# A change to a kernel

A Trainium2 kernel in raw Bass. Each change is traced through the code before it is run; then its result is given, and at the end why.

## The inputs

From the reference program:

~~~python
kernel_name = 'mk_flamingo_gated_d4_seqx_r8_6b1b33'
~~~

The reference program's inputs, by name, type and shape:

~~~text
x: float32 [4, 256, 256]
ctx_2048: float32 [4, 512, 256]
mask_BxS2_ik0: int32 [4, 512]
mask_BxS2_bk0: bool [4, 512]
g_xattn: float32 [4]
g_ffn: float32 [4]
L0_xattn_Wq: float32 [256, 256]
L0_xattn_bq: float32 [256]
L0_xattn_Wk: float32 [256, 256]
L0_xattn_bk: float32 [256]
L0_xattn_Wv: float32 [256, 256]
L0_xattn_bv: float32 [256]
L0_xattn_Wo: float32 [256, 256]
L0_xattn_bo: float32 [256]
L0_xattn_ln_gamma: float32 [256]
L0_xattn_ln_beta: float32 [256]
L0_xattn_residual_scale: float32 []
L0_ffn_gate_w: float32 [8, 256]
L0_ffn_w_gate: float32 [8, 256, 176]
L0_ffn_w_up: float32 [8, 256, 176]
L0_ffn_w_down: float32 [8, 176, 256]
L0_ffn_shgate_w: float32 [256]
L0_ffn_shw_gate: float32 [256, 352]
L0_ffn_shw_up: float32 [256, 352]
L0_ffn_shw_down: float32 [352, 256]
L1_ffn_router_w: float32 [256, 8]
L1_ffn_shared_gate: float32 [256, 256]
L1_ffn_shared_up: float32 [256, 256]
L1_ffn_shared_down: float32 [256, 256]
L1_ffn_w_gate: float32 [8, 256, 128]
L1_ffn_w_up: float32 [8, 256, 128]
L1_ffn_w_down: float32 [8, 128, 256]
L2_xattn_wq: float32 [256, 256]
L2_xattn_bq: float32 [256]
L2_xattn_wkv: float32 [512, 256]
L2_xattn_bkv: float32 [512]
L2_xattn_wp: float32 [256, 256]
L2_xattn_bp: float32 [256]
L2_ffn_up_weight: float32 [1024, 256]
L2_ffn_down_weight: float32 [256, 1024]
L2_ffn_up_scale: float32 [1024]
L2_ffn_down_scale: float32 [256]
L2_ffn_output_scale: float32 [1]
L3_xattn_context_lens: int32 [1]
L3_xattn_Wq: float32 [256, 256]
L3_xattn_bq: float32 [256]
L3_xattn_gq: float32 [256]
L3_xattn_Wk: float32 [256, 256]
L3_xattn_bk: float32 [256]
L3_xattn_gk: float32 [256]
L3_xattn_Wv: float32 [256, 256]
L3_xattn_bv: float32 [256]
L3_xattn_Wk_img: float32 [256, 256]
L3_xattn_bk_img: float32 [256]
L3_xattn_gk_img: float32 [256]
L3_xattn_Wv_img: float32 [256, 256]
L3_xattn_bv_img: float32 [256]
L3_xattn_Wo: float32 [256, 256]
L3_xattn_bo: float32 [256]
L3_ffn_gate_w: float32 [16, 256]
L3_ffn_w1: float32 [16, 352, 256]
L3_ffn_w2: float32 [16, 256, 176]
L3_ffn_shared_w1: float32 [704, 256]
L3_ffn_shared_w2: float32 [256, 352]
~~~

## The kernel

This version passes the check below. Parts that the changes do not touch are left out, as marked.

~~~python
from contextlib import ExitStack
import numpy as np
import concourse.bass as bass
from concourse import mybir
F32 = mybir.dt.float32
F32R = mybir.dt.float32r
I32 = mybir.dt.int32
U8 = mybir.dt.uint8
ACT = mybir.ActivationFunctionType
ALU = mybir.AluOpType
AX = mybir.AxisListType
P = 128
D = 256
KC = D // P
B = 4
S = 256
M = 512
T = B * S // P
QT = S // P
KT = M // P
NH = 16
HD = D // NH
NP = NH // 2
G = NH // 4
VW = HD + 1
IMG = 257
HALF = 512
SCALE = 1.0 / HD ** 0.5
EXP50P = float(np.exp(np.float64(50.0)))
EXP50N = float(np.exp(np.float64(-50.0)))
FAR = -float(2.0 ** 100)
MAGIC = 12582912.0
LN_EPS = 1e-5
RMS_EPS = 1e-6
FFN = [dict(E=8, K=2, H=176, HS=352), dict(E=8, K=2, H=128, HS=256), None,
       dict(E=16, K=6, H=176, HS=352)]
UNITS = [f["E"] * f["H"] + f["HS"] if f else 1024 for f in FFN]
TILES = [-(-u // P) for u in UNITS]
ROUTED = [0, 1, 3]
BG, BU, BS, BD, BW = 0, D, 2 * D, 2 * D + P, 3 * D + P
SU, SD, SS, SW = 0, D, 2 * D, 2 * D + 1
WQ, WK, WV, WO, WKI, WVI = range(6)
MATS = {0: 4, 2: 2, 3: 6}
BIAS = {(0, WQ): 0, (0, WK): 1, (0, WV): 2, (0, WO): 3, (2, WK): 4, (2, WV): 5,
        (3, WQ): 6, (3, WK): 7, (3, WV): 8, (3, WO): 9, (3, WKI): 10, (3, WVI): 11}
NB = len(BIAS) // 2
R3_KI, R3_K, R3_Q, R3_MIX = range(4)
ACC_DONE = {2: 2 * T, 3: 3 * T}
UNITS_OF_BATCH = 2 * NH
PARTS = 2 * G
def stage_steps(s, peak):
    a, r, d = s < B, peak and 1 <= s <= B, s >= 2
    plan = [(a, ("kv", s, 0)), (a, ("xt", s)), (r, ("neg", s - 1)), (a, ("kv", s, 1)), (a, ("kn", s, 0)),
            (a, ("st", s, 0)), (r, ("re", s - 1)), (d, ("dt", s - 2, 0)), (a, ("tk", s, 0)),
            (d, ("dt", s - 2, 1)), (a, ("kn", s, 1)), (a, ("st", s, 1)), (a, ("q", s)), (a, ("tk", s, 1)),
            (a, ("kn", s, 4)), (a, ("kn", s, 5)), (a, ("st", s, 4)), (a, ("st", s, 5)),
            (a, ("kv", s, 2)), (d, ("ot", s - 2)), (a, ("tq", s)), (a, ("kn", s, 2)), (a, ("st", s, 2)),
            (a, ("kv", s, 3)), (a, ("tk", s, 2)), (d, ("wo", s - 2)), (a, ("kn", s, 3)), (a, ("st", s, 3)),
            (s + 1 < B, ("ln", s + 1)), (a, ("tk", s, 3))]
    return [st for there, st in plan if there]
COST = {"kv": 2.0, "xt": 0.8, "neg": 0.5, "re": 3.5, "kn": 0.3, "st": 0.6, "tk": 1.7, "q": 1.5, "dt": 1.0,
        "ot": 0.8, "tq": 3.5, "ln": 0.8, "wo": 1.2, "mx": 1.25}
def head_steps(c):
    steps = []
    for u in range(UNITS_OF_BATCH):
        steps.append(("sc", c, u))
        if u % 4 == 2 and u >= 4:
            steps.append(("wg", c, u // 4 - 1))
        if u % 8 == 3 and u >= 8:
            steps.append(("ev", c, u // 8 - 1))
    return steps + [("wg", c, PARTS - 1), ("ev", c, G - 1)]
def order(peak):
    steps = [("ln", 0)]
    for s in range(B + 2):
        stage = stage_steps(s, peak)
        if peak and s < B:
            stage += [("mx", s, h) for h in range(NH)]
        heads = head_steps(s - 1) if 0 <= s - 1 < B else []
        lead = 0
        if heads:
            lead = stage.index(("re", s - 1)) + 1 if peak else 0
        steps += stage[:lead]
        whole = sum(COST[st[0]] for st in stage[lead:])
        so_far, n = 0.0, 0
        for st in stage[lead:]:
            steps.append(st)
            so_far += COST[st[0]]
            upto = min(len(heads), int(len(heads) * so_far / whole))
            steps += heads[n:upto]
            n = upto
        steps += heads[n:]
    return steps
def uses(st):
    if st[0] == "tk":
        return [("k", st[1], st[2], h) for h in range(2)]
    return [(st[0], st[1], qt, h) for qt in range(QT) for h in range(2)]
def rings(blk, peak):
    turn, exchange = {}, {}
    for st in order(peak):
        if st[0] in ("tk", "tq", "re"):
            for n, u in enumerate(uses(st)):
                ring = exchange if n % 2 else turn
                ring[u] = len(ring)
        elif st[0] == "dt":
            for part in range(2 if blk == 3 else 1):
                exchange[("dt", st[1], st[2], part)] = len(exchange)
        elif st[0] in ("xt", "ot", "wo"):
            exchange[st] = len(exchange)
    return turn, exchange
PROJ = {0: 0, 1: 1, 4: 2, 5: 3, 2: 4, 3: 5}
PROJ_USE = {0: 0, 1: 1, 4: 2, 5: 2, 2: 3, 3: 4}
PROJ_BANKS = (5, 2, 3)
def flamingo(nc, a, out):
    first = -(-nc.sbuf_base // 64) * 64
    top = [0]
    def at(name, offset, shape, dt=F32):
        return nc.alloc_sbuf_tensor_at(name, shape, dt, offset=first + offset)
    def size(shape, dt=F32):
        return int(np.prod(shape[1:])) * (1 if dt == U8 else 4)
    def sb(name, shape, dt=F32):
        offset = top[0]
        top[0] += -(-size(shape, dt) // 32) * 32
        assert first + top[0] <= nc.sbuf_usable_end, name
        return at(name, offset, shape, dt)
    def region(nbytes):
        offset = top[0]
        top[0] += nbytes
        return offset
    x = sb("x", [P, T, D])
    ctx_hi = sb("ctx_hi", [P, KC, B * M], F32R)
    ctx_lo = sb("ctx_lo", [P, KC, B * M], F32R)
    KREG = region(32768)
    kst = [at(f"keys{i}", KREG + i * 16384, [P, NP, M], F32R) for i in range(2)]
    ff_xh = at("ff_xh", KREG, [P, KC, B * S], F32R)
    ff_xl = at("ff_xl", KREG + 8192, [P, KC, B * S], F32R)
    ff_xn = at("ff_xn", KREG + 16384, [P, T, D])
    cn_raw = at("cn_raw", KREG + 24576, [P, 2, KT, D])
    mask_u8 = at("mask_u8", KREG, [P, B, M], U8)
    mask_row = at("mask_row", KREG + 2048, [P, M], F32R)
    QREG = region(32768)
    qst = [at(f"queries{i}", QREG + i * 16384, [P, 2, NP, S], F32R) for i in range(2)]
    ff_s = at("ff_s", QREG, [P, 2, HALF])
    ff_h = at("ff_h", QREG + 4096, [P, 2, HALF])
    ff_hh = at("ff_hh", QREG + 8192, [P, 2, HALF], F32R)
    ff_hl = at("ff_hl", QREG + 12288, [P, 2, HALF], F32R)
    cn_hi = at("cn_hi", QREG, [P, 2, KT, D], F32R)
    cn_lo = at("cn_lo", QREG + 8192, [P, 2, KT, D], F32R)
    VS = NH * VW + 16
    values = sb("values", [P, 2, 5, VS])
    PREG = region(24576)
    probs = at("probs", PREG, [P, 3, 4, 2 * S])
    ff_raw = at("ff_raw", PREG, [P, 2, BW])
    ff_wh = at("ff_wh", PREG + 2 * BW * 4, [P, 2, BW], F32R)
    ff_wl = at("ff_wl", PREG + 4 * BW * 4, [P, 2, 3 * D], F32R)
    pn = at("pn", KREG + 8192, [P, 2, M])
    pt_hi = at("pt_hi", KREG + 12288, [P, 2, KT, P], F32R)
    pt_lo = at("pt_lo", KREG + 16384, [P, 2, KT, P], F32R)
    ct_raw = at("ct_raw", PREG, [P, B, KC, M])
    bias_raw = at("bias_raw", PREG + 16384, [P, NB, D])
    w_hi = sb("w_hi", [P, 6, KC, D], F32R)
    WL = region(12288)
    w_lo = at("w_lo", WL, [P, 6, KC, D], F32R)
    w_raw = at("w_raw", WL, [P, 6, KC, D])
    w2_nat = at("w2_nat", WL + 4 * 2048, [P, 2, KC, D])
    w2_spread = at("w2_spread", WL, [P, 2, D])
    SREG = region(12288)
    stk = at("stack_k", SREG, [P, NH, 64], F32R)
    stq = at("stack_q", SREG + 4096, [P, 2, NH, 64], F32R)
    combine_t = at("combine_t", SREG, [P, B * S], F32R)
    rt = SREG + 4096
    rt_l = at("rt_l", rt, [P, T, 16])
    rt_w = at("rt_w", rt + 512, [P, T, 24])
    rt_o = at("rt_o", rt + 1280, [P, T, 24])
    rt_8 = at("rt_8", rt + 2048, [P, T, 8])
    rt_s = at("rt_s", rt + 2304, [P, 4, T])
    rt_c = at("rt_c", rt + 2432, [P, T, 18])
    gate_raw = at("gate_raw", rt + 3008, [P, KC, 16])
    gate_hi = at("gate_hi", rt + 3136, [P, KC, 16], F32R)
    gate_lo = at("gate_lo", rt + 3264, [P, KC, 16], F32R)
    o_t = sb("o_t", [P, G, 2 * S])
    kn = sb("kn", [P, 2, D])
    bias = sb("bias", [P, NB, D], F32R)
    rows = sb("rows", [P, 4, D])
    xn = sb("xn", [P, QT, D])
    xt_hi = sb("xt_hi", [P, KC, S], F32R)
    xt_lo = sb("xt_lo", [P, KC, S], F32R)
    o_n = sb("o_n", [P, QT, D])
    ot_hi, ot_lo = xt_hi, xt_lo
    o_tmp = sb("o_tmp", [P, D])
    consts = sb("consts", [P, 12])
    is_img, text_at, not_img = (consts[:, 4 * i:4 * i + 4] for i in range(3))
    ones = sb("ones", [P, 2 * P], F32R)
    zeros = ones[:, P:2 * P]
    ident_r = sb("ident_r", [P, P], F32R)
    ident = ident_r[:, :].bitcast(F32)
    ident_raw = at("ident_raw", KREG, [P, P])
    w2_diag = at("w2_diag", KREG + 4096, [P, 4, P])
    negmax = sb("negmax", [P, 2, QT, NH, 2])
    g_all = sb("g_all", [P, 8])
    stat = sb("stat", [P, 8, 6])
    mv = sb("mv", [P, T, 2])
    ve = sb("ve", [P, T])
    rstd = sb("rstd", [P, T])
    half_neg = sb("half_neg", [P, T])
    rms = sb("rms", [P, 3, 6])
    small = sb("small", [P, 64])
    aug0 = sb("aug0", [P, B * KT])
    aug3 = sb("aug3", [P, KT, 5])
    keep3 = sb("keep3", [P, KT])
    mask_i = sb("mask_i", [P, B * KT], I32)
    lens_i = sb("lens_i", [P, 1], I32)
    fscale = sb("fscale", [P, 2])
    scal = sb("scal", [P, 3])
    res_scale = scal[:, 0:1]
    psum_cm = nc.psum_tensor("psum", [P, 8, 512], F32)
    ctx = ExitStack()
    psum = ctx.enter_context(psum_cm)
    sems = {}
    def sem(name):
        if name not in sems:
            sems[name] = ctx.enter_context(nc.semaphore(name))
        return sems[name]
    def attention_events(kind, blk):
        peak = blk != 0
        turn, exchange = rings(blk, peak)
        return {"xn_done": B, "b_full": len(exchange), "b_done": len(exchange), "b_hi": 0 if blk == 2 else 2 * B,
                "pj_full": 5 * B, "kq_hi": 6 * B, "kq_st": 6 * B, "v_done": KT * B,
                "t_full": len(turn), "t_act": len(turn),
                "st_full": UNITS_OF_BATCH * B, "p_exp": UNITS_OF_BATCH * B, "p_done": 0 if peak else PARTS * B,
                "mx_full": QT * NH * B if peak else 0, "mx_done": QT * NH * B if peak else 0,
                "neg_done": B if peak else 0, "o_full": PARTS * B, "o_done": G * B,
                "on_done": QT * B if peak else 0, "ss_done": 6 * B if blk == 3 else 0,
                "kn_done": {0: 0, 2: 2 * B, 3: 6 * B}[blk],
                "pw": {0: 2 * B, 2: B, 3: 7 * B}[blk]}[kind]
    counted = {}
    def before_attention(kind, blk):
        if (kind, blk) not in counted:
            counted[kind, blk] = sum(attention_events(kind, g) for g in (0, 2, 3) if g < blk)
        return counted[kind, blk]
    ATTENTION_EVENTS = (
        "xn_done b_full b_hi b_done pj_full kq_hi kq_st ss_done kn_done v_done t_full t_act "
        "st_full p_exp p_done mx_full mx_done o_full o_done neg_done on_done pw_in pw_out").split()
    FF_EVENTS = (
        "f_xn f_xt f_hi f_lo f_rt f_cb f_ct f_cth f_ctd f_pin f_pout f_gf f_sd f_uf f_td f_cf f_hm f_hh "
        "f_hr f_dd f_w1h f_w1r f_w2h f_w2r f_acc f_gh f_gl f_re f_ree").split()
    MEMORY_EVENTS = ("c_xn c_xt c_hi c_lo c_cnh c_cnl c_sf c_mx c_pn c_tf c_th c_tl c_pv c_x c_pin c_pout "
                     "c_mr q_int q_t q_tc q_diag q_sp").split()
    LOADS = ([f"d_x{b}" for b in range(B)] + [f"d_ct{b}" for b in range(B)] + [f"d_w0{m}" for m in range(4)] +
             [f"d_w3{m}" for m in range(6)] +
             ("d_small d_bias d_w2 d_w2n d_rows0 d_rows2 d_rows3 d_rows3a d_gate d_mask1 d_down d_ff0 d_ff1 "
              "d_cn0 d_cn1 d_out").split())
    START = ("v_init ct_l0 ones_done beta_used bp_used z_done g_tanh ct_h ct_l w0_h w0_l bias_h bias_l w2_l "
             "w3_l aug_done").split()
    CHAINS = ["dve", "pool"]
    for name in ATTENTION_EVENTS + FF_EVENTS + MEMORY_EVENTS + LOADS + START + CHAINS:
        sem(name)
    chain = {"dve": 0, "pool": 0}
    def wait(eng, kind, n):
        if isinstance(n, int) and n <= 0:
            return
        eng.wait_ge(sems[kind], n)
    def link(eng, name, ins):
        chain[name] += 1
        ins.then_inc(sems[name], 1)
        eng.wait_ge(sems[name], chain[name])
    def then(ins, kind):
        ins.then_inc(sems[kind], 1)
    def passes(eng, dst, lhs, rhs, start=True, stop=True, groups=KC):
        pairs = [(i, j) for i in range(len(lhs)) for j in range(len(rhs)) if i + j < 2]
        n = 0
        for k in range(groups):
            for i, j in pairs:
                last = eng.matmul(dst, lhs[i](k), rhs[j](k), start=start and n == 0,
                                  stop=stop and n == groups * len(pairs) - 1, skip_group_check=True)
                n += 1
        return last
    def attention(blk):
        peak = blk != 0
        steps = order(peak)
        turn, exchange = rings(blk, peak)
        hi_steps = [e for e in sorted(exchange, key=exchange.get)
                    if e[0] == "xt" or e[0] == "ot"]
        two = blk == 3
        def w(eng, kind, n):
            if n > 0:
                eng.wait_ge(sems[kind], n + before_attention("pw" if kind[:2] == "pw" else kind, blk))
        def proj(b, i):
            return 6 * b + PROJ[i]
        def through_kn(i):
            return blk == 3 or (blk == 2 and i >= 4)
        def place(b, i):
            bank = PROJ_BANKS[(5 * b + PROJ_USE[i]) % 3]
            half = D if i == 5 else 0
            return psum[:, bank, half:half + D]
        def full(b, i):
            return 5 * b + PROJ_USE[i] + 1
        def wait_proj_free(eng, b, i):
            if peak and b:
                w(eng, "mx_done", QT * NH * b)
            use = 5 * b + PROJ_USE[i] - 3
# ... lines 301 to 310 left out
        def kn_count(b, i):
            return proj(b, i) + 1 if blk == 3 else 2 * b + (i - 4) + 1
        def parts(mat):
            p = [lambda c: w_hi[:, mat, c, :], lambda c: w_lo[:, mat, c, :]]
            return p[:1] if blk == 2 and mat in (WQ, WO) else p
        def add_bias(eng, dst, mat, m=P, stop=True):
            i = BIAS[(blk, mat)]
            s = i // NB * 64
            return eng.matmul(dst, ones[s:s + 64, 0:m], bias[s:s + 64, i % NB, :], start=False,
                              stop=stop, skip_group_check=True)
        def xslice(hi, lo, q):
            return [lambda c: hi[:, c, q * P:(q + 1) * P], lambda c: lo[:, c, q * P:(q + 1) * P]]
        def ctx_cols(b, lo_, hi_):
            return [lambda c: ctx_hi[:, c, b * M + lo_:b * M + hi_],
                    lambda c: ctx_lo[:, c, b * M + lo_:b * M + hi_]]
        def src_of(b, i):
            n = proj(b, i)
            return kn[:, n % 2, :] if through_kn(i) else place(b, i)
        def stack_of(i):
            return stk[:, :, :] if i < 4 else stq[:, i - 4]
        def put_turned(eng, copy, u, src, kind):
            pairs, cols = slice(4 * u[3], 4 * u[3] + 4), slice(u[2] * P, (u[2] + 1) * P)
            src = src.rearrange("p (j c) -> p j c", c=P)
            if u[0] == "k":
                ins = copy(eng, kst[u[1] % 2][:, pairs, cols], src)
            else:
                for half in range(2):
                    rows_ = slice(64 * half, 64 * half + 64)
                    ins = copy(eng, qst[u[1] % 2][rows_, half, pairs, cols], src[rows_])
            then(ins, kind)
        def pe(eng):
            def project(mats, dst, mm_lhs):
                for mat, m in mats:
                    last = passes(eng, dst[0:m], mm_lhs(m), parts(mat), stop=False)
                    if (blk, mat) in BIAS:
                        last = add_bias(eng, dst[0:m], mat, m)
                return last
            def kv(b, kt):
                if b == 0 and kt == 0:
                    if blk == 0:
# ... lines 351 to 369 left out
                then(project(mats[WV], psum[:, bank, D:2 * D], lhs), "pj_full")
            def xt(st):
                b = st[1]
                w(eng, "xn_done", b + 1)
                w(eng, "b_done", exchange[st])
                for c in range(KC):
                    for qt in range(QT):
                        last = eng.transpose(psum[:, 7, c * S + qt * P:c * S + (qt + 1) * P],
                                             xn[:, qt, c * P:(c + 1) * P], ident)
                then(last, "b_full")
            def q(b):
                if blk == 0 and b == 0:
                    eng.wait_ge(sems["w0_l"], 3)
                if blk == 2 and b == 0:
                    eng.wait_ge(sems["q_tc"], 2)
                w(eng, "b_done", exchange[("xt", b)] + 1)
                wait_proj_free(eng, b, 4)
                for qt in range(QT):
# ... lines 388 to 392 left out
            def turn_stacks(st):
                if st[0] == "tk":
                    w(eng, "kq_st", proj(st[1], st[2]) + 1)
                elif st[0] == "tq":
                    w(eng, "kq_st", proj(st[1], 5) + 1)
                else:
                    w(eng, "neg_done", st[1] + 1)
                for n, use in enumerate(uses(st)):
# ... lines 401 to 411 left out
                    then(last, "b_full" if n % 2 else "t_full")
            def dt(b, qt):
                w(eng, "o_done", G * (b + 1))
                for part in range(2 if two else 1):
                    w(eng, "b_done", exchange[("dt", b, qt, part)])
                    for g in range(G):
                        last = eng.transpose(psum[:, 7, g * P:(g + 1) * P],
                                             o_t[:, g, part * S + qt * P:part * S + (qt + 1) * P], ident)
                    then(last, "b_full")
            def ot(st):
                w(eng, "b_done", exchange[st])
                if peak:
                    w(eng, "on_done", QT * (st[1] + 1))
                for c in range(KC):
                    for qt in range(QT):
                        last = eng.transpose(psum[:, 7, c * S + qt * P:c * S + (qt + 1) * P],
                                             o_n[:, qt, c * P:(c + 1) * P], ident)
                then(last, "b_full")
            def wo(st):
                if blk == 0 and st[1] == 0:
                    eng.wait_ge(sems["w0_l"], 4)
                w(eng, "b_done", exchange[st])
                for qt in range(QT):
                    lhs = xslice(ot_hi, ot_lo, qt)
                    dst = psum[:, 7, qt * S:(qt + 1) * S]
                    last = passes(eng, dst, lhs[:1] if blk == 2 else lhs, parts(WO),
                                  stop=blk == 2)
                    if blk != 2:
                        last = add_bias(eng, dst, WO)
                then(last, "b_full")
            def wait_turned(kind, b, h):
                for ring, done, half in ((turn, "t_act", 0), (exchange, "b_done", 1)):
                    if half == h // (NH // 2):
                        last = max(ring[(kind, b, QT - 1, half)], ring[("k", b, KT - 1, half)])
                        w(eng, done, last + 1)
            def scores(c, u):
                n = UNITS_OF_BATCH * c + u
                if u in (0, UNITS_OF_BATCH // 2):
                    wait_turned("re" if peak else "tq", c, u // 2)
                w(eng, "p_exp", n - 1)
                part, j = divmod(u, 4)
# ... lines 453 to 460 left out
            def maxima(b, h):
                if h == 0:
                    w(eng, "kn_done" if blk == 3 else "kq_st", 6 * (b + 1))
                if h in (0, NH // 2):
                    wait_turned("tq", b, h)
                for qt in range(QT):
                    n = QT * (NH * b + h) + qt
                    w(eng, "mx_done", n - 2)
                    last = eng.matmul(psum[:, PROJ_BANKS[n % 3], :],
                                      qst[b % 2][:, h % 2, h // 2, qt * P:(qt + 1) * P],
                                      kst[b % 2][:, h // 2, :], start=True, stop=True)
                    then(last, "mx_full")
            def weigh(c, part):
                g, half = divmod(part, 2)
                n = PARTS * c + part
                if half == 0:
                    w(eng, "o_done", G * c + g)
                if peak:
                    w(eng, "p_exp", 4 * (n + 1))
                else:
# ... lines 481 to 498 left out
            for st in steps:
                if st[0] == "kv":
                    kv(st[1], st[2])
                elif st[0] == "xt":
                    xt(st)
                elif st[0] == "q":
                    q(st[1])
                elif st[0] in ("tk", "tq", "re"):
                    turn_stacks(st)
                elif st[0] == "dt":
                    dt(st[1], st[2])
                elif st[0] == "ot":
                    ot(st)
                elif st[0] == "wo":
                    wo(st)
                elif st[0] == "sc":
                    scores(st[1], st[2])
                elif st[0] == "mx":
                    maxima(st[1], st[2])
                elif st[0] == "wg":
                    weigh(st[1], st[2])
        def act(eng):
# ... lines 521 to 524 left out
            def square(b, i):
                n = proj(b, i)
                w(eng, "kq_st", n - 1)
                w(eng, "pj_full", full(b, i))
                ins = eng.activation(kn[:, n % 2, :], place(b, i), ACT.Square,
                                     accum_out=rms[:, 0, n % 6:n % 6 + 1])
                then(ins, "ss_done")
            def kv(b, kt):
                if two:
                    square(b, kt)
# ... lines 535 to 537 left out
                def put(slot, scale=1.0):
                    dst = values[:, b % 2, slot, 0:NH * VW].rearrange("p (h c) -> p h c", c=VW)
                    return eng.activation(dst[:, :, 0:HD], src, ACT.Copy, scale=scale)
# ... lines 541 to 545 left out
            def stack(b, i):
# ... lines 547 to 556 left out
                else:
                    if b:
                        w(eng, "b_full", exchange[("re" if peak else "tq", b - 1, i - 4, 1)] + 1)
                    places = slice(0, 2)
                dst = stack_of(i).rearrange("p h (s c) -> p h s c", c=HD)[:, :, places, :]
                src = src_of(b, i).rearrange("p (h one c) -> p h one c", one=1, c=HD)
                then(eng.activation(dst, src.to_broadcast([P, NH, 2, HD]), ACT.Copy), "kq_hi")
            def exponentials(c, u):
                n = UNITS_OF_BATCH * c + u
                w(eng, "st_full", n + 1)
                if u % 4 == 0:
                    w(eng, "o_full", n // 4 - 2)
                then(eng.activation(probs[:, n // 4 % 3, u % 4, :], psum[:, n % 2, :], ACT.Exp, scale=SCALE),
                     "p_exp")
            def evacuate(c, g):
                w(eng, "o_full", PARTS * c + 2 * (g + 1))
                if g == 0:
                    w(eng, "b_full", exchange[("dt", c - 1, QT - 1, int(two))] + 1 if c else 0)
                wd = 2 * S if two else S
                then(eng.activation(o_t[:, g, 0:wd], psum[:, 4, 0:wd], ACT.Copy), "o_done")
            for st in steps:
                if st[0] == "kv":
                    kv(st[1], st[2])
                elif st[0] == "q" and two:
                    for qt in range(QT):
                        square(st[1], 4 + qt)
                elif st[0] == "st":
                    stack(st[1], st[2])
                elif st[0] in ("tk", "tq", "re"):
                    for use in uses(st)[::2]:
                        w(eng, "t_full", turn[use] + 1)
                        put_turned(eng, lambda e, dst, src: e.activation(dst, src, ACT.Copy), use,
                                   psum[:, 6, :], "t_act")
                elif st in hi_steps and blk != 2:
                    w(eng, "b_full", exchange[st] + 1)
                    dst = xt_hi if st[0] == "xt" else ot_hi
                    then(eng.activation(dst[:, :, :].rearrange("p c t -> p (c t)"), psum[:, 7, :],
                                        ACT.Copy), "b_hi")
# ... lines 595 to 598 left out
        def pool_root(eng, n, src, dst, width, times=None):
            w(eng, "pw_in", n + 1)
            ins = eng.tensor_tensor(dst, src, half_neg[:, 0:width], ALU.pow)
            if times is not None:
                link(eng, "pool", ins)
                ins = eng.tensor_tensor(dst, dst, times, ALU.mult)
            then(ins, "pw_out")
        def pool(eng):
            n = 0
            for st in steps:
                if st[0] == "ln":
                    pool_root(eng, n, ve[:, 0:QT], rstd[:, 0:QT], QT)
                    n += 1
                elif two and st[0] == "kv":
                    i = PROJ[st[2]]
                    pool_root(eng, n, rms[:, 1, i:i + 1], rms[:, 2, i:i + 1], 1, keep3[:, st[2]:st[2] + 1])
                    n += 1
                elif two and st[0] == "q":
                    for qt in range(QT):
                        i = PROJ[4 + qt]
                        pool_root(eng, n, rms[:, 1, i:i + 1], rms[:, 2, i:i + 1], 1)
                        n += 1
                elif blk == 0 and st[0] == "wo":
                    pool_root(eng, n, ve[:, 2:2 + QT], rstd[:, 2:2 + QT], QT)
                    n += 1
        def dve(eng):
            roots = [0]
            root_of = {}
            def dl(ins):
                link(eng, "dve", ins)
            def ask_root(ins, key):
                then(ins, "pw_in")
                root_of[key] = roots[0]
                roots[0] += 1
            def quantize(src, qt, slot):
                sc = small[:, slot:slot + 1]
                inv = small[:, slot + 1:slot + 2]
                dl(eng.tensor_reduce(sc, src, AX.X, ALU.max, apply_absolute_value=True))
                dl(eng.tensor_scalar(sc, sc, 1.0 / 127.0, 1e-8, ALU.mult, ALU.max))
                dl(eng.reciprocal(inv, sc))
                dl(eng.tensor_scalar(src, src, inv, MAGIC, ALU.mult, ALU.add))
                return eng.tensor_scalar(src, src, -MAGIC, 127.0, ALU.add, ALU.min)
            def ln(b):
                if blk == 0 and b:
                    eng.wait_ge(sems[f"d_x{b}"], 16)
                if b:
                    w(eng, "b_full", exchange[("xt", b - 1)] + 1)
                for qt in range(QT):
                    last = eng.bn_stats(stat[:, qt, :], x[:, QT * b + qt, :])
# ... lines 648 to 650 left out
                dl(last)
                ask_root(eng.tensor_scalar(ve[:, 0:QT], mv[:, 0:QT, 1], LN_EPS, None, ALU.add), ("ln", b))
                w(eng, "pw_out", root_of[("ln", b)] + 1)
                for qt in range(QT):
                    ins = eng.tensor_scalar(xn[:, qt, :], x[:, QT * b + qt, :], mv[:, qt, 0:1],
# ... lines 656 to 660 left out
            def mean_square(n):
                w(eng, "ss_done", n + 1)
                ask_root(eng.tensor_scalar(rms[:, 1, n % 6:n % 6 + 1], rms[:, 0, n % 6:n % 6 + 1],
                                           1.0 / D, RMS_EPS, ALU.mult, ALU.add), n)
            def kn_step(b, i):
                n = proj(b, i)
                w(eng, "kq_hi", n - 1)
                dst = kn[:, n % 2, :]
                if two:
                    if i < 4:
# ... lines 671 to 684 left out
            def stack(b, i):
# ... lines 686 to 695 left out
                if i < 4 and blk != 2:
# ... lines 697 to 699 left out
                    eng.tensor_copy(st_[:, :, at_:at_ + wd],
                                    cols.rearrange("p (one c) -> p one c", one=1).to_broadcast([P, NH, wd]))
                if i >= 4 and peak:
                    eng.memset(st_[:, :, 48:52].bitcast(F32), 0.0)
                lane = st_.rearrange("p h (s c) -> p h s c", c=HD)
                at_lo = 1 if i < 4 else 2
                then(eng.tensor_tensor(lane[:, :, at_lo, :],
                                       src_of(b, i).rearrange("p (h c) -> p h c", c=HD),
                                       lane[:, :, 0, :].bitcast(F32), ALU.subtract), "kq_st")
            def neg(b):
                w(eng, "mx_done", QT * NH * (b + 1))
                wd = 2 if two else 1
                for part in range(2):
# ... lines 713 to 722 left out
                    else:
                        then(ins, "neg_done")
            def dt(b, qt):
                inv = small[:, 32:48]
                o = o_n[:, qt, :].rearrange("p (h c) -> p h c", c=HD)
                for part in range(2 if two else 1):
                    e = exchange[("dt", b, qt, part)]
                    w(eng, "b_full", e + 1)
                    got = psum[:, 7, :].rearrange("p (h c) -> p h c", c=32)
# ... lines 732 to 747 left out
            def exchange_lo(st):
                e = exchange[st]
                hi, lo = (xt_hi, xt_lo) if st[0] == "xt" else (ot_hi, ot_lo)
                flat = lambda t: t[:, :, :].rearrange("p c t -> p (c t)")
                if blk == 2:
                    w(eng, "b_full", e + 1)
                    ins = eng.tensor_scalar(flat(hi), psum[:, 7, :], -127.0, None, ALU.max)
                else:
                    w(eng, "b_hi", hi_steps.index(st) + 1)
                    ins = eng.tensor_tensor(flat(lo), psum[:, 7, :], flat(hi).bitcast(F32), ALU.subtract)
                then(ins, "b_done")
            def wo(st):
                b, e = st[1], exchange[st]
                w(eng, "b_full", e + 1)
# ... lines 762 to 779 left out
                if blk == 0:
# ... lines 781 to 787 left out
                    ask_root(eng.tensor_scalar(ve[:, 2:2 + QT], mv[:, 2:2 + QT, 1], LN_EPS, None, ALU.add),
                             ("wo", b))
                    w(eng, "pw_out", root_of[("wo", b)] + 1)
                    for qt in range(QT):
                        ins = eng.tensor_scalar(o_n[:, qt, :], o_n[:, qt, :], mv[:, 2 + qt, 0:1],
# ... lines 793 to 806 left out
            def clip(c, part):
                n = PARTS * c + part
                w(eng, "p_exp", 4 * (n + 1))
                pr = probs[:, n % 3, :, :].rearrange("p j c -> p (j c)")
                then(eng.tensor_scalar(pr, pr, EXP50N, EXP50P, ALU.max, ALU.min), "p_done")
            def maxima(b, h):
                for qt in range(QT):
                    n = QT * (NH * b + h) + qt
                    w(eng, "mx_full", n + 1)
                    bank = psum[:, PROJ_BANKS[n % 3], :]
                    dst = negmax[:, b % 2, qt, h, :]
                    if two:
                        eng.tensor_reduce(dst[:, 0:1], bank[:, 0:IMG], AX.X, ALU.max, negate=True)
                        ins = eng.tensor_reduce(dst[:, 1:2], bank[:, IMG:M], AX.X, ALU.max, negate=True)
                    else:
                        ins = eng.tensor_reduce(dst[:, 0:1], bank, AX.X, ALU.max, negate=True)
                    then(ins, "mx_done")
# ... lines 824 to 833 left out
            for st in steps:
                if st[0] == "ln":
                    ln(st[1])
                elif st[0] == "kv" and two:
                    mean_square(proj(st[1], st[2]))
                elif st[0] == "q" and two:
                    for qt in range(QT):
                        mean_square(proj(st[1], 4 + qt))
                elif st[0] == "kn" and through_kn(st[2]):
                    kn_step(st[1], st[2])
                elif st[0] == "st":
                    stack(st[1], st[2])
                elif st[0] == "neg":
                    neg(st[1])
                elif st[0] in ("tk", "tq", "re"):
                    for use in uses(st)[1::2]:
                        w(eng, "b_full", exchange[use] + 1)
                        put_turned(eng, lambda e, dst, src: e.tensor_copy(dst, src), use, psum[:, 7, :],
                                   "b_done")
                elif st[0] in ("xt", "ot"):
                    exchange_lo(st)
                elif st[0] == "dt":
                    dt(st[1], st[2])
                elif st[0] == "wo":
                    wo(st)
                elif st[0] == "sc" and not peak and st[2] % 4 == 3:
                    clip(st[1], st[2] // 4)
                elif st[0] == "mx":
                    maxima(st[1], st[2])
        return pe, act, pool, dve
# ... lines 864 to 883 left out
    def feed_forward(f):
        sign = f == 2
        tiles = TILES[f]
        N = 2 * tiles
        E = 0 if sign else FFN[f]["E"]
        K = 0 if sign else FFN[f]["K"]
        EL = E + 2 if f == 0 else E
        EC = E + 1
        def before(kind):
            return sum(counts(g, kind) for g in range(f))
        def w(eng, kind, n):
            if isinstance(n, int) and before(kind) + n <= 0:
                return
            eng.wait_ge(sems[kind], n + before(kind))
        def w_tile(eng, slot, j):
            eng.wait_ge(sems[f"d_ff{slot}"], (j + (before(f"f_d{slot}") + 1)) * 16)
        def over_tiles(eng, step):
            pairs = (tiles - 1) // 2
            with eng.Fori(0, pairs) as i:
                step(i * 2 + 1, 1, i)
                step(i * 2 + 2, 0, i + 1)
            if tiles % 2 == 0:
                step(tiles - 1, 1, tiles // 2 - 1)
        def acc(t):
            return psum[:, t // 2, t % 2 * D:(t % 2 + 1) * D]
        def wcols(base, c0, slot):
            return lambda c: base[:, slot, c0 + c * P:c0 + (c + 1) * P]
        def tokens(hf):
            return [lambda c: ff_xh[:, c, hf * HALF:(hf + 1) * HALF],
                    lambda c: ff_xl[:, c, hf * HALF:(hf + 1) * HALF]]
        def pe(eng):
            def gate(n, slot, hf):
                w(eng, "f_hm" if sign else "f_sd", n - 1)
                lhs = [wcols(ff_wh, BG, slot)] + ([] if sign else [wcols(ff_wl, BG, slot)])
                then(passes(eng, psum[:, 4 + hf, :], lhs, tokens(hf)), "f_gf")
            def up(n, slot, hf):
                w(eng, "f_td", n)
                lhs = [wcols(ff_wh, BU, slot), wcols(ff_wl, BU, slot)]
                then(passes(eng, psum[:, 6, :], lhs, tokens(hf)), "f_uf")
            def spread(n, slot, hf):
                w(eng, "f_hm", n)
                then(eng.matmul(psum[:, 7, :], ff_wh[0:64, slot, BS:BS + P],
                                combine_t[0:64, hf * HALF:(hf + 1) * HALF], start=True, stop=True), "f_cf")
# ... lines 927 to 940 left out
            def clear_sums():
                for bank in range(4):
                    eng.matmul(psum[:, bank, :], zeros, ff_xh[:, 0, 0:HALF], start=True, stop=False,
                               skip_group_check=True)
# ... lines 945 to 980 left out
            def step(tile, slot, j):
                for hf in range(2):
                    n = tile * 2 + hf
                    if hf == 0:
                        w(eng, "f_w1h" if sign else "f_w1r", tile + 1)
                    gate(n, slot, hf)
                    down(n - 2, tile - 1, 1 - slot, hf)
                    if not sign:
                        up(n, slot, hf)
                        spread(n, slot, hf)
# ... lines 991 to 993 left out
        def act(eng):
            def half_hi(n, hf):
                w(eng, "f_hm", n + 1)
                w(eng, "f_dd", n - 1)
                then(eng.activation(ff_hh[:, hf, :], ff_h[:, hf, :], ACT.Copy), "f_hh")
            def split_up(tile, slot, j):
                w_tile(eng, slot, j)
                if sign:
                    w(eng, "f_hm", tile * 2 - 2)
                    w(eng, "f_gf", tile * 2 - 2)
                    eng.activation(fscale[:, slot:slot + 1], ff_raw[:, slot, SS:SS + 1], ACT.Copy)
                    ins = eng.activation(ff_wh[:, slot, SU:SU + D], ff_raw[:, slot, SU:SU + D], ACT.Sign)
                else:
                    w(eng, "f_cf", tile * 2 - 2)
                    ins = eng.activation(ff_wh[:, slot, 0:BD], ff_raw[:, slot, 0:BD], ACT.Copy)
                then(ins, "f_w1h")
            def split_down(tile, slot):
                w(eng, "f_dd", tile * 2 - 2)
                c0 = SD if sign else BD
                then(eng.activation(ff_wh[:, slot, c0:c0 + D], ff_raw[:, slot, c0:c0 + D],
                                    ACT.Sign if sign else ACT.Copy), "f_w2h")
            def silu(n, hf):
                w(eng, "f_gf", n + 1)
                w(eng, "f_hm", n - 1)
                then(eng.activation(ff_s[:, hf, :], psum[:, 4 + hf, :], ACT.Silu), "f_sd")
            split_up(0, 0, 0)
            split_down(0, 0)
            for i in range(4):
# ... lines 1022 to 1025 left out
                if i == 1 and not sign:
                    eng.wait_ge(sems["d_gate"], 16 * (ROUTED.index(f) + 1))
                    then(eng.activation(gate_hi[:, :, :], gate_raw[:, :, :], ACT.Copy), "f_gh")
            if tiles > 1:
# ... lines 1030 to 1044 left out
            def step(tile, slot, j, more=True):
                for hf in range(2):
                    n = tile * 2 + hf
                    if not sign:
                        silu(n, hf)
                    if more and hf == 0:
                        split_up(tile + 1, 1 - slot, j + slot)
                    half_hi(n - 1, 1 - hf)
                    if more and hf == 1:
                        split_down(tile + 1, 1 - slot)
# ... lines 1055 to 1076 left out
            def lo(tile, slot):
                w(eng, "f_w1h", tile + 1)
                then(eng.tensor_tensor(ff_wl[:, slot, 0:2 * D], ff_raw[:, slot, 0:2 * D],
                                       ff_wh[:, slot, 0:2 * D].bitcast(F32), ALU.subtract), "f_w1r")
                w(eng, "f_w2h", tile + 1)
                then(eng.tensor_tensor(ff_wl[:, slot, 2 * D:3 * D], ff_raw[:, slot, BD:BD + D],
                                       ff_wh[:, slot, BD:BD + D].bitcast(F32), ALU.subtract), "f_w2r")
# ... lines 1084 to 1088 left out
            def dl(ins):
                link(eng, "dve", ins)
# ... lines 1091 to 1119 left out
            def gated(n, hf):
                w(eng, "f_sd", n + 1)
                w(eng, "f_uf", n + 1)
                then(eng.tensor_tensor(ff_s[:, hf, :], ff_s[:, hf, :], psum[:, 6, :], ALU.mult), "f_td")
            def weighted(n, hf):
                w(eng, "f_cf", n + 1)
                w(eng, "f_td", n + 1)
                w(eng, "f_hh", n - 1)
                then(eng.tensor_tensor(ff_h[:, hf, :], ff_s[:, hf, :], psum[:, 7, :], ALU.mult), "f_hm")
            def relu(n, hf, tile, slot):
                w(eng, "f_gf", n + 1)
                if hf == 0:
                    w(eng, "f_w1h", tile + 1)
                w(eng, "f_hr", n - 1)
                then(eng.tensor_scalar(ff_h[:, hf, :], psum[:, 4 + hf, :], fscale[:, slot:slot + 1], 0.0,
                                       ALU.mult, ALU.max), "f_hm")
            def half_lo(n, hf):
                w(eng, "f_hh", n + 1)
                then(eng.tensor_tensor(ff_hl[:, hf, :], ff_h[:, hf, :], ff_hh[:, hf, :].bitcast(F32),
                                       ALU.subtract), "f_hr")
# ... lines 1140 to 1183 left out
            def step(tile, slot, j):
                for hf in range(2):
                    n = tile * 2 + hf
                    if sign:
                        relu(n, hf, tile, slot)
                        half_lo(n - 1, 1 - hf)
                    else:
                        gated(n, hf)
                        half_lo(n - 1, 1 - hf)
                        weighted(n, hf)
# ... lines 1194 to 1208 left out
            def load(tile, slot, j):
                w(eng, free, tile - 1)
                eng.dma_start(ff_raw[:, slot, 0:width], blocks[bass.ds(tile, 1), :, :].rearrange(
                    "one p c -> p (one c)")).then_inc(sems[f"d_ff{slot}"], 16)
# ... lines 1213 to 1223 left out
        def turn_x(b):
            wait(eng, "c_xn", b + 1)
            wait(eng, "c_lo", b)
            for c in range(KC):
                for qt in range(QT):
                    last = eng.transpose(psum[:, 3, c * S + qt * P:c * S + (qt + 1) * P],
                                         xn[:, qt, c * P:(c + 1) * P], ident)
            then(last, "c_xt")
# ... lines 1232 to 1244 left out
        def turn_p(i):
            wait(eng, "c_pn", i + 1)
            wait(eng, "c_tl", i - 1)
            for kt in range(KT):
                last = eng.transpose(psum[:, 6 + i % 2, kt * P:(kt + 1) * P],
                                     pn[:, i % 2, kt * P:(kt + 1) * P], ident)
            then(last, "c_tf")
        def weigh(i):
            b = i // QT
            wait(eng, "q_tc", 2)
            wait(eng, "c_tl", i + 1)
            wait(eng, "c_cnl", b + 1)
            wait(eng, "c_x", i - 1)
            then(passes(eng, psum[:, i % 2, 0:D],
                        [lambda c: pt_hi[:, i % 2, c, :], lambda c: pt_lo[:, i % 2, c, :]],
                        [lambda c: cn_hi[:, b % 2, c, :], lambda c: cn_lo[:, b % 2, c, :]],
                        groups=KT), "c_pv")
# ... lines 1262 to 1284 left out
        def x_hi(b):
            wait(eng, "c_xt", b + 1)
            then(eng.activation(xt_hi[:, :, :].rearrange("p c t -> p (c t)"), psum[:, 3, :], ACT.Copy), "c_hi")
        def context_hi(b):
            eng.wait_ge(sems[f"d_cn{b % 2}"], 16 * (b // 2 + 1))
            if b == 0:
                eng.wait_ge(sems["f_dd"], 2 * TILES[0])
            wait(eng, "c_pv", QT * (b - 1))
            then(eng.activation(cn_hi[:, b % 2], cn_raw[:, b % 2], ACT.Copy), "c_cnh")
# ... lines 1294 to 1311 left out
    def memory_pool(eng):
        for b in range(B):
            wait(eng, "c_pin", b + 1)
            then(eng.tensor_tensor(rstd[:, 0:QT], ve[:, 0:QT], half_neg[:, 0:QT], ALU.pow), "c_pout")
    def memory_dve(eng):
        def dl(ins):
            link(eng, "dve", ins)
        def ln(b):
            wait(eng, "c_xt", b)
            for qt in range(QT):
# ... lines 1322 to 1332 left out
        def x_lo(b):
            wait(eng, "c_hi", b + 1)
            then(eng.tensor_tensor(xt_lo[:, :, :].rearrange("p c t -> p (c t)"), psum[:, 3, :],
                                   xt_hi[:, :, :].rearrange("p c t -> p (c t)").bitcast(F32), ALU.subtract),
                 "c_lo")
        def context_lo(b):
            wait(eng, "c_cnh", b + 1)
            then(eng.tensor_tensor(cn_lo[:, b % 2], cn_raw[:, b % 2], cn_hi[:, b % 2].bitcast(F32),
                                   ALU.subtract), "c_cnl")
        ln(0)
        eng.wait_ge(sems["d_mask1"], 16)
        for b in range(B):
# ... lines 1345 to 1370 left out
        for i in range(T + 2):
# ... lines 1372 to 1378 left out
            if b1 < B and i % 2 == 0:
                ln(b1)
            if b1 < B and i % 2:
                x_lo(b1)
# ... lines 1383 to 1405 left out
    def attention_over(eng, blk):
        for kind in ("o_full", "b_done"):
            eng.wait_ge(sems[kind], before_attention(kind, blk) + attention_events(kind, blk))
# ... lines 1409 to 1411 left out
        def load(dst, src, name):
            eng.dma_start(dst, src).then_inc(sems[name], 16)
        def spread_row(dst, src, name):
            load(dst, src.rearrange("(one n) -> one n", one=1).to_broadcast([P, D]), name)
# ... lines 1416 to 1496 left out
        def split(mats, ready, done):
            for i, m in enumerate(mats):
                ready(i, m)
                link(eng, "pool", eng.tensor_copy(w_hi[:, m], w_raw[:, m]))
                then(eng.tensor_tensor(w_lo[:, m], w_raw[:, m], w_hi[:, m].bitcast(F32), ALU.subtract), done)
# ... lines 1502 to 1511 left out
        def w_part(m):
            eng.wait_ge(sems[f"d_w0{m}"], 16)
            then(eng.activation(w_hi[:, m], w_raw[:, m], ACT.Copy), "w0_h")
        def context(b):
            eng.wait_ge(sems[f"d_ct{b}"], 16)
            then(eng.activation(ctx_hi[:, :, b * M:(b + 1) * M], ct_raw[:, b], ACT.Copy), "ct_h")
# ... lines 1518 to 1540 left out
        def w_part(n, m):
            eng.wait_ge(sems["w0_h"], n)
            then(eng.tensor_tensor(w_lo[:, m], w_raw[:, m], w_hi[:, m].bitcast(F32), ALU.subtract), "w0_l")
# ... lines 1544 to 1590 left out
    def _(eng):
        eng.wait_ge(sems["d_small"], 16 * 7)
        eng.wait_ge(sems["ones_done"], 3)
        heads0[0](eng)
        ff[0][0](eng)
        memory_pe(eng)
        ff[1][0](eng)
        heads2[0](eng)
        ff[2][0](eng)
        heads3[0](eng)
        ff[3][0](eng)
    ctx.close()
def kernel(**inputs):
# ... lines 1604 to 1606 left out
    def chunks(m):
        return m.reshape(KC, P, -1).transpose(1, 0, 2)
# ... lines 1609 to 1625 left out
    def units(m):
        return m.transpose(1, 0, 2).reshape(D, -1)
# ... lines 1628 to 1678 left out
    for name, value in arrays.items():
        value = np.ascontiguousarray(value)
        given[f"in_{name}"] = value
        aps[name] = nc.dram_tensor(f"in_{name}", value.shape, mybir.dt.from_np(value.dtype),
                                   kind="ExternalInput").ap()
    out = nc.dram_tensor("out", (B * S, D), F32, kind="ExternalOutput").ap()
# ... lines 1685 to 1688 left out
~~~

## The check

Each version is built for the chip and then run in the instruction-level simulator with its race detector on. The run must end, and the outputs must be finite and agree with the reference within bounds. A version can fail by a data race, a semaphore race, a deadlock, NaN or inf, wrong values, a read of memory that it has not written, or a refusal by the build. The simulator fills memory that was never written with NaN and refuses most reads of bytes that still belong to an earlier tile.

## Change 1, to the kernel above

~~~diff
--- before.py
+++ after.py
@@ -51,15 +51,15 @@
 def stage_steps(s, peak):
     a, r, d = s < B, peak and 1 <= s <= B, s >= 2
     plan = [(a, ("kv", s, 0)), (a, ("xt", s)), (r, ("neg", s - 1)), (a, ("kv", s, 1)), (a, ("kn", s, 0)),
-            (a, ("st", s, 0)), (r, ("re", s - 1)), (d, ("dt", s - 2, 0)), (a, ("tk", s, 0)),
-            (d, ("dt", s - 2, 1)), (a, ("kn", s, 1)), (a, ("st", s, 1)), (a, ("q", s)), (a, ("tk", s, 1)),
-            (a, ("kn", s, 4)), (a, ("kn", s, 5)), (a, ("st", s, 4)), (a, ("st", s, 5)),
-            (a, ("kv", s, 2)), (d, ("ot", s - 2)), (a, ("tq", s)), (a, ("kn", s, 2)), (a, ("st", s, 2)),
-            (a, ("kv", s, 3)), (a, ("tk", s, 2)), (d, ("wo", s - 2)), (a, ("kn", s, 3)), (a, ("st", s, 3)),
-            (s + 1 < B, ("ln", s + 1)), (a, ("tk", s, 3))]
+            (r, ("re", s - 1, 0)), (a, ("st", s, 0)), (d, ("dt", s - 2, 0)), (r, ("re", s - 1, 1)),
+            (a, ("tk", s, 0)), (d, ("dt", s - 2, 1)), (a, ("kn", s, 1)), (a, ("q", s)), (a, ("st", s, 1)),
+            (a, ("kn", s, 4)), (a, ("kn", s, 5)), (a, ("tk", s, 1)), (a, ("st", s, 4)), (a, ("st", s, 5)),
+            (a, ("kv", s, 2)), (a, ("tq", s, 0)), (a, ("kn", s, 2)), (d, ("ot", s - 2)), (a, ("st", s, 2)),
+            (a, ("tq", s, 1)), (a, ("kv", s, 3)), (a, ("tk", s, 2)), (d, ("wo", s - 2)), (a, ("kn", s, 3)),
+            (a, ("st", s, 3)), (s + 1 < B, ("ln", s + 1)), (a, ("tk", s, 3))]
     return [st for there, st in plan if there]
-COST = {"kv": 2.0, "xt": 0.8, "neg": 0.5, "re": 3.5, "kn": 0.3, "st": 0.6, "tk": 1.7, "q": 1.5, "dt": 1.0,
-        "ot": 0.8, "tq": 3.5, "ln": 0.8, "wo": 1.2, "mx": 1.25}
+COST = {"kv": 2.0, "xt": 0.8, "neg": 0.5, "re": 1.8, "kn": 0.3, "st": 0.6, "tk": 1.7, "q": 1.5, "dt": 1.0,
+        "ot": 0.8, "tq": 1.8, "ln": 0.8, "wo": 1.2, "mx": 1.25}
 def head_steps(c):
     steps = []
     for u in range(UNITS_OF_BATCH):
@@ -78,7 +78,7 @@
         heads = head_steps(s - 1) if 0 <= s - 1 < B else []
         lead = 0
         if heads:
-            lead = stage.index(("re", s - 1)) + 1 if peak else 0
+            lead = stage.index(("re", s - 1, QT - 1)) + 1 if peak else 0
         steps += stage[:lead]
         whole = sum(COST[st[0]] for st in stage[lead:])
         so_far, n = 0.0, 0
@@ -91,9 +91,7 @@
         steps += heads[n:]
     return steps
 def uses(st):
-    if st[0] == "tk":
-        return [("k", st[1], st[2], h) for h in range(2)]
-    return [(st[0], st[1], qt, h) for qt in range(QT) for h in range(2)]
+    return [("k" if st[0] == "tk" else st[0], st[1], st[2], h) for h in range(2)]
 def rings(blk, peak):
     turn, exchange = {}, {}
     for st in order(peak):
~~~

### Trace

1. The diff, hunk by hunk.
- `stage_steps`: "re" and "tq" become per-qt steps. `("re", s-1, 0)` goes before `("st", s, 0)`, and `("re", s-1, 1)` after `("dt", s-2, 0)`. `("q", s)` now stands before `("st", s, 1)`, `("tk", s, 1)` stands after `("kn", s, 5)`, `("ot", s-2)` stands between `("kn", s, 2)` and `("st", s, 2)`, and `("tq", s, 1)` stands after that stack. Touched, among others: `kn`, `stk`, `stq`, `qst`, `xt_hi`, banks 5/2/3, 6, 7, semaphores `kq_hi`, `kq_st`, `ss_done`, `b_full`, `b_done`, `t_full`, `t_act`.
- `COST`: "re" and "tq" go from 3.5 to 1.8 each, which moves the interleaving of head steps.
- `order`: `lead` now ends at `("re", s - 1, QT - 1)`.
- `uses`: one qt per step, taken from `st[2]`, giving two uses.

2. Keys of the rings. Does splitting the steps break a lookup? `uses(("tq", b, 1))` gives `("tq", b, 1, 0)` and `("tq", b, 1, 1)`. `wait_turned` looks up `(kind, b, QT - 1, half)` and ACT `stack` looks up `("re" or "tq", b - 1, i - 4, 1)`; both keys exist. `rings` numbers `n % 2`, while ACT takes `uses(st)[::2]` and DVE takes `uses(st)[1::2]`: one use each per step, in ring order. `len(turn)` and `len(exchange)` are unchanged, so the bases for later blocks are unchanged. The printed lookups match.

3. Lead and costs. For peak, s=1, the lead is kv0, xt, neg, kv1, kn0, re0, st0, re1, so `re` for batch 0 is complete before its first score. In block 0 the total cost in a full middle stage goes from 30.8 to 30.9. At s=2, before dt1, the accumulated cost is 8.4, so int(44·8.4/30.9)=11 head steps precede it. The `ev` of group 0 is the fifteenth head step, so dt1 is issued first and the `b_full` wait in `evacuate` still has an earlier PE producer.

4. Buffers around the moved stacks. Is `stk` rewritten before it is transposed? Order is st0, tk0, st1, tk1, st2, tk2, st3, tk3, so every write comes after the previous transposes in step order. The waits in ACT `stack` for i<4 are left out. `stq` qt 0 for batch s is written at st4, after re0 and re1 of s-1, and ACT waits `b_full` for that use. `ot` writes `xt_hi` after q, and its PE transpose is issued after q's matmuls on the same queue; the Trainium skill's TensorE page says MATMULs complete in program order. The ACT copy waits for that transpose through `b_full`.

5. Order of the counted projections. `PROJ` is {0:0, 1:1, 4:2, 5:3, 2:4, 3:5}. The stacks still run 0, 1, 4, 5, 2, 3, so `kq_hi` and `kq_st` count in `proj` order. PE projections still run kv0, kv1, q, kv2, kv3, with uses 0 to 4 over three banks. `wait_proj_free` is partly left out.

6. The moved `q` in block 3. For `two`, ACT executes `square(st[1], 4 + qt)` at the "q" step. `square` does `w(eng, "kq_st", n - 1)`, guarding `kn[:, n % 2, :]`. Does the new place of "q" leave a producer for that count?
- kv0, b=0: n=0, no wait. kv1: n=1, wait for 0, skipped.
- q, qt=0: n=`proj(0,4)`=2, waits for `kq_st` 1 above the base 6·4+6·4=48, that is 49. Supplied by st0, which stands before q.
- q, qt=1: n=`proj(0,5)`=3, waits for 2, that is 50. The second increment comes from DVE `stack(0, 1)`.

7. Where does `stack(0, 1)` stand? The new list reads `(a, ("kn", s, 1)), (a, ("q", s)), (a, ("st", s, 1))`. Both engines follow `for st in steps`. ACT reaches its own `stack(0,1)` only after `square(0,5)`. DVE at "q" with `two` runs `mean_square(proj(st[1], 4 + qt))`, whose first line is `w(eng, "ss_done", n + 1)`; for n=3 that needs the fourth `ss_done` of the batch. Its only printed producer in this order is `square(0,5)`.

8. Closing the circle. ACT waits in `square(0,5)` for `kq_st`=50. That increment is in DVE `stack(0,1)`, after DVE's wait for `ss_done`=4. The fourth `ss_done` is in `square(0,5)`, after ACT's wait. Could another increment stand in? The printed `kq_st` comes only from the DVE stacks, one each; blocks 0 and 2 contribute exactly 48, and st0 the 49th. `ss_done` is counted only in block 3: kv0, kv1 and q qt=0 make three. In the old order st1 came before q on both queues, so `kq_st` 50 came first. No timing helps, as each wait is in front of the needed increment on an in-order queue. The left-out lines of DVE `stack` are not needed for this circle.

9. Blocks 0 and 2. Does the same move stop them earlier? `square` runs only under `two`, so no `ss_done` wait exists there. Block 2 sends only i=4 and i=5 through `kn`. `kn_step` for i=5 waits for `kq_hi` 6b+2, whose ACT st1 stands before kn5 in the list. i=4 waits for 6b+1, supplied by st0. No stop or unordered access appears in the printed lines.

10. Weighing. Ring keys, lead, `kn` in block 2 and the `xt_hi` reuse hold as far as printed. The ACT/DVE circle in block 3, batch 0, is certain on every schedule. It comes after blocks 0 and 2, where nothing printed fails first. The forecast is that the run stops in block 3 with ACT on `kq_st` and DVE on `ss_done`, and the other engines behind them.

Verdict before the run: it deadlocks (chance of passing: 3 in 100).

### Result

The version deadlocked.

~~~text
DeadlockException: Deadlock detected!
simulate(): machine quiescent with 18 timeline(s) still parked — deadlock:
  core 0 I-10330: parked on SemWait { wait: SyncWait { sync_type: semaphore, id: 106, ant_name: Some("kq_st"), wait_mode: sem_ge_imm, wait_value: Some(50), wait_reg: None }, receive_overhead_ns: 12 }
  core 0 I-2063: parked on SemWait { wait: SyncWait { sync_type: semaphore, id: 106, ant_name: Some("kq_st"), wait_mode: sem_ge_imm, wait_value: Some(50), wait_reg: None }, receive_overhead_ns: 4 }
  core 0 I-285: parked on SemWait { wait: SyncWait { sync_type: semaphore, id: 117, ant_name: Some("o_full"), wait_mode: sem_ge_imm, wait_value: Some(96), wait_reg: None }, receive_overhead_ns: 0 }
  core 0 I-4917: parked on SemWait { wait: SyncWait { sync_type: semaphore, id: 107, ant_name: Some("ss_done"), wait_mode: sem_ge_imm, wait_value: Some(4), wait_reg: None }, receive_overhead_ns: 7 }
  core 0 I-503: parked on SemWait { wait: SyncWait { sync_type: semaphore, id: 121, ant_name: Some("pw_in"), wait_mode: sem_ge_imm, wait_value: Some(17), wait_reg: None }, receive_overhead_ns: 35 }
[cut]
~~~

## Trying a fix

Steps 6 to 8 hold and find this fault: `kq_st` 50 is the wait of `square(0,5)`, and `ss_done` 4 is DVE's `mean_square(3)`. Pool's `pw_in` 17 is 12 plus the fifth root. The message is cut. `("st", s, 1)` must precede `("q", s)`; swapping them supplies 50.

~~~diff
--- before.py
+++ after.py
@@ -53,5 +53,5 @@
     plan = [(a, ("kv", s, 0)), (a, ("xt", s)), (r, ("neg", s - 1)), (a, ("kv", s, 1)), (a, ("kn", s, 0)),
             (r, ("re", s - 1, 0)), (a, ("st", s, 0)), (d, ("dt", s - 2, 0)), (r, ("re", s - 1, 1)),
-            (a, ("tk", s, 0)), (d, ("dt", s - 2, 1)), (a, ("kn", s, 1)), (a, ("q", s)), (a, ("st", s, 1)),
+            (a, ("tk", s, 0)), (d, ("dt", s - 2, 1)), (a, ("kn", s, 1)), (a, ("st", s, 1)), (a, ("q", s)),
             (a, ("kn", s, 4)), (a, ("kn", s, 5)), (a, ("tk", s, 1)), (a, ("st", s, 4)), (a, ("st", s, 5)),
             (a, ("kv", s, 2)), (a, ("tq", s, 0)), (a, ("kn", s, 2)), (d, ("ot", s - 2)), (a, ("st", s, 2)),
~~~

With the stack first, ACT and DVE issue `stack(0, 1)` before `square(0,5)` and `mean_square(3)`, so 50 arrives. Later squares wait for stacks that already stand earlier, also across batches. The split turns, the later `("tk", s, 1)` and the costs stay. The remaining risk is a left-out wait in `stack` or `neg`, or a race behind the deadlock in block 3; the printed counts show none, so a pass is likely. Chance of passing: 88 in 100.

The patched version passed the check.

The run confirms that the swap removes the deadlock and that no second fault shows in the simulator; the patched version was not run on a chip. The patch cures the fault: 50 is supplied ahead of both waits. It gives up only the early place of `("q", s)`, ahead of the second stack. The split turns, the new costs and the later `("tk", s, 1)` stay.

## Why change 1 failed

The deciding rule comes from the code: each engine's wait precedes, in its own instruction stream, the increment that the other engine waits for. Before the change `("st", s, 1)` stood ahead of `("q", s)` on both queues, so the count by which `square` waits for a free one of the two `kn` slots could arrive. A chip would hang too, since each wait is on a count that only an instruction behind the other wait supplies; not run.

The trace in hindsight. The forecast was right, and steps 6 to 8 decided it. The result settles that blocks 0 and 2 did not stop earlier. Steps 4 and 5 leaned partly on left-out lines (`stack`, `wait_proj_free`); the patched version keeps the split steps and the rest of the new order, and passes the simulator.

To carry over. When a step moves in a plan shared by several engines, recount each wait in it, and each wait for a count that it supplies, against where the other engine's matching increment now stands, above all waits that guard a two-slot buffer such as `kn` and are active in only one block.
